# A change to a kernel

A Trainium2 kernel in raw Bass. Each change is traced through the code before it is run; then its result is given, and at the end why.

## The inputs

From the reference program:

~~~python
kernel_name = 'mk_decoder_postln_d4_seqx_r8_2b7f1e'
~~~

The reference program's inputs, by name, type and shape:

~~~text
x: float32 [8, 56, 256]
ctx_512: float32 [8, 1500, 64]
L0_attn_Wq: float32 [256, 2048]
L0_attn_Wk: float32 [256, 1024]
L0_attn_Wv: float32 [256, 1024]
L0_attn_Wg: float32 [256, 8]
L0_attn_Wc: float32 [2048, 256]
L0_attn_bc: float32 [256]
L0_xattn_Wq: float32 [2048, 256]
L0_xattn_w_kc_q: float32 [16, 128, 192]
L0_xattn_w_kc_kv: float32 [16, 128, 64]
L0_xattn_W_qr: float32 [16, 192, 64]
L0_xattn_W_kr: float32 [16, 64, 64]
L0_xattn_Wo: float32 [256, 2048]
L0_ffn_w_router: float32 [256, 128]
L0_ffn_w_gate: float32 [256, 1024]
L0_ffn_w_up: float32 [256, 1024]
L0_ffn_w_down: float32 [128, 256]
L0_ffn_amplitudes: float32 [128, 8, 2]
L0_ffn_expert_scale: float32 [128]
L0_ffn_shared_w_gate: float32 [256, 256]
L0_ffn_shared_w_up: float32 [256, 256]
L0_ffn_shared_w_down: float32 [256, 256]
L1_attn_q_weight: float32 [256, 256]
L1_attn_k_weight: float32 [256, 256]
L1_attn_v_weight: float32 [256, 256]
L1_attn_o_weight: float32 [256, 256]
L1_attn_q_bias: float32 [256]
L1_attn_k_bias: float32 [256]
L1_attn_v_bias: float32 [256]
L1_attn_o_bias: float32 [256]
L1_xattn_Wq: float32 [256, 256]
L1_xattn_Wkv_expand: float32 [512, 64]
L1_xattn_Wout: float32 [256, 256]
L1_ffn_router_w: float32 [16, 256]
L1_ffn_router_bias: float32 [16]
L1_ffn_Wu: float32 [16, 256, 128]
L1_ffn_Wg: float32 [16, 256, 128]
L1_ffn_Wd: float32 [16, 128, 256]
L1_ffn_Su: float32 [1, 256, 256]
L1_ffn_Sg: float32 [1, 256, 256]
L1_ffn_Sd: float32 [1, 256, 256]
L2_attn_q_w: float32 [256, 256]
L2_attn_kv_w: float32 [128, 256]
L2_attn_c_w: float32 [256, 256]
L2_xattn_Wq: float32 [2048, 256]
L2_xattn_w_kc_q: float32 [16, 128, 192]
L2_xattn_w_kc_kv: float32 [16, 128, 64]
L2_xattn_W_qr: float32 [16, 192, 64]
L2_xattn_W_kr: float32 [16, 64, 64]
L2_xattn_Wo: float32 [256, 2048]
L2_ffn_gate_w: float32 [8, 256]
L2_ffn_w_gate: float32 [8, 128, 256]
L2_ffn_w_up: float32 [8, 128, 256]
L2_ffn_w_down: float32 [8, 256, 128]
L2_ffn_sh_gate: float32 [256, 256]
L2_ffn_sh_up: float32 [256, 256]
L2_ffn_sh_down: float32 [256, 256]
L2_ffn_se_gate_w: float32 [1, 256]
L3_attn_norm_w: float32 [256]
L3_attn_wq: float32 [2048, 256]
L3_attn_wk: float32 [2048, 256]
L3_attn_wv: float32 [2048, 256]
L3_attn_wo: float32 [256, 2048]
L3_attn_qA: float32 [16, 256]
L3_attn_qB: float32 [2048, 16]
L3_attn_kA: float32 [16, 256]
L3_attn_kB: float32 [2048, 16]
L3_attn_vA: float32 [16, 256]
L3_attn_vB: float32 [2048, 16]
L3_attn_oA: float32 [16, 2048]
L3_attn_oB: float32 [256, 16]
L3_xattn_Wq: float32 [2048, 256]
L3_xattn_w_kc_q: float32 [16, 128, 192]
L3_xattn_w_kc_kv: float32 [16, 128, 64]
L3_xattn_W_qr: float32 [16, 192, 64]
L3_xattn_W_kr: float32 [16, 64, 64]
L3_xattn_Wo: float32 [256, 2048]
L3_ffn_router_w: float32 [8, 256]
L3_ffn_wg: float32 [8, 256, 176]
L3_ffn_wu: float32 [8, 256, 176]
L3_ffn_wd: float32 [8, 176, 256]
L3_ffn_sg: float32 [256, 352]
L3_ffn_su: float32 [256, 352]
L3_ffn_sd: float32 [352, 256]
~~~

## The kernel

This version passes the check below. Parts that the changes do not touch are left out, as marked.

~~~python
import concourse.bass as bass
from concourse import mybir
from contextlib import ExitStack
F32 = mybir.dt.float32
ALU = mybir.AluOpType
ACT = mybir.ActivationFunctionType
AX = mybir.AxisListType
B, T, D = 8, 56, 256
TP = 64
NT = B * T
J = B // 2
KT = D // 128
# ... lines 13 to 17 left out
        self.handle = handle
        self.base = 0
        self.n = 0
    def next(self):
        self.n += 1
        return self.handle, 1
    def at(self, k):
        return self.base + k
    def last(self):
        return self.base + self.n
class Core:
# ... lines 29 to 49 left out
        self.ps = ctx.enter_context(nc.psum_tensor("ps", [128, 8, 512], F32))
        self.loaded = {}
        self.shared, self.taken = [], 0
    def at(self, off, n, parts=128):
        assert off + n <= ARENA, (off, n)
        return self.arena[0:parts, off:off + n]
    def sem(self, name):
        return Sem(self.ctx.enter_context(self.nc.semaphore(name)))
    def stage_sem(self):
        if self.taken == len(self.shared):
            self.shared.append(self.sem("stage_%d" % self.taken))
        self.taken += 1
        sem = self.shared[self.taken - 1]
        sem.base, sem.n = sem.base + sem.n, 0
        return sem
    def load(self, eng, group, items):
        if group not in self.loaded:
            self.loaded[group] = self.sem("load_" + group)
# ... lines 68 to 86 left out
                halves = [(dst[n], self.dram[name][n]) for n in (slice(0, 112), slice(112, LP))]
            for to, src in halves:
                eng.dma_start(to, src).then_inc(self.loaded[group].handle, 16)
                self.loaded[group].n += 16
class Stage:
    def __init__(self, c, name):
        self.c, self.name = c, name
        c.taken = 0
        self.copied_dve, self.copied_act = c.stage_sem(), c.stage_sem()
        self.dve_chain = c.stage_sem()
        self.act_chain = c.stage_sem()
        self.y_done = c.stage_sem()
        self.var_ready = c.stage_sem()
        self.std_ready = c.stage_sem()
        self.factored = c.stage_sem()
        self.normed_dve = c.stage_sem()
        self.normed_act = c.stage_sem()
        self.x_turned = c.stage_sem()
        self.summed, self.groups, self.by_act = True, [range(J)], [0, 1]
# ... lines 106 to 112 stand in the diff
        if self.copied_dve.base:
            eng.wait_ge(self.copied_dve.handle, self.copied_dve.base)
            eng.wait_ge(self.copied_act.handle, self.copied_act.base)
def keep_busy(c, bank, n, rhs=None, cols=512):
    rhs = c.ctx_feat[:, 0, :] if rhs is None else rhs
    for _ in range(n):
        c.nc.tensor.matmul(c.ps[:, bank, 0:cols], c.ident[:], rhs[:, 0:cols], start=True, stop=True, skip_group_check=True)
def y_of(c, s, j):
    bank, half = s.y[j]
    return c.ps[:, bank, half * D:(half + 1) * D]
def next_residual(c, j):
    bank, half = Y_BANKS[j]
    c.nc.tensor.matmul(c.ps[:, bank, half * D:(half + 1) * D], c.ident[:], c.x_tok[:, j, :], start=half == 0, stop=False,
                       skip_group_check=True)
Y_BANKS = [(0, 0), (0, 1), (1, 0), (1, 1)]
def residual(c, s, js=range(J)):
    for j in js:
        c.nc.tensor.matmul(y_of(c, s, j), c.ident[:], c.x_tok[:, j, :], start=s.y[j][1] == 0, stop=False,
                           skip_group_check=True)
def norm_statistics(c, s, dve, js):
    for j in js:
        dve.wait_ge(s.y_done.handle, s.y_done.at(1 + max(i for i in range(J) if s.y[i][0] == s.y[j][0])))
        if s.summed:
            c.nc.vector.bn_stats(c.stats[:, j, :], y_of(c, s, j)).then_inc(*s.dve_chain.next())
        else:
            c.nc.vector.tensor_tensor(c.x_tok[:, j, :], y_of(c, s, j), c.x_tok[:, j, :], ALU.add).then_inc(*s.dve_chain.next())
            dve.wait_ge(s.dve_chain.handle, s.dve_chain.last())
            c.nc.vector.bn_stats(c.stats[:, j, :], c.x_tok[:, j, :]).then_inc(*s.dve_chain.next())
    dve.wait_ge(s.dve_chain.handle, s.dve_chain.last())
    for j in js:
        c.nc.vector.bn_aggr(c.mv[:, j, :], c.stats[:, j, :]).then_inc(*s.var_ready.next())
def norm_factors(c, s, dve, js):
    a, b = js[0], js[-1] + 1
    dve.wait_ge(s.var_ready.handle, s.var_ready.at(b))
    dve.wait_ge(s.std_ready.handle, s.std_ready.at(s.groups.index(js) + 1))
    c.nc.vector.reciprocal(c.rstd[:, a:b], c.std[:, a:b]).then_inc(*s.dve_chain.next())
    dve.wait_ge(s.dve_chain.handle, s.dve_chain.last())
    if any(j in s.by_act for j in js):
        c.nc.vector.scalar_tensor_tensor(out=c.shift[:, a:b], in0=c.mv[:, a:b, 0], scalar=-1.0, in1=c.rstd[:, a:b],
                                         op0=ALU.mult, op1=ALU.mult).then_inc(*s.factored.next())
def norm_apply(c, s, j):
    c.nc.vector.tensor_scalar(s.dest[:, j, :], y_of(c, s, j) if s.summed else c.x_tok[:, j, :], c.mv[:, j, 0:1],
                              c.rstd[:, j:j + 1], ALU.subtract, ALU.mult).then_inc(*s.normed_dve.next())
# ... lines 156 to 161 stand in the diff
    for js in s.groups if groups is None else groups:
        if not s.stats_first:
            norm_statistics(c, s, dve, js)
        norm_factors(c, s, dve, js)
        for j in js:
            if j not in s.by_act:
                norm_apply(c, s, j)
    if groups is None and not last:
        norm_out(c, s, dve)
def norm_out(c, s, dve):
    for j in range(J):
        if j not in s.by_act:
            dve.wait_ge(s.x_turned.handle, s.x_turned.at(s.order.index(j) + 1))
            if s.rms is not None:
                dve.wait_ge(c.loaded["L3_small"].handle, 16 * 3)
                for k in range(KT):
                    c.nc.vector.tensor_scalar(c.x_feat[:, k, 2 * j:2 * j + 2, :], turned(c, s, j)[:, k], s.rms[:, k:k + 1], None,
                                              ALU.mult).then_inc(*s.copied_dve.next())
                continue
            c.nc.vector.tensor_copy(c.x_feat[:, :, 2 * j:2 * j + 2, :], turned(c, s, j)).then_inc(*s.copied_dve.next())
def norm_scalar(c, s, act, last):
    c.nc.scalar.activation(c.warm[:], c.eps[:], ACT.Sqrt).then_inc(*s.act_chain.next())
    if s.stats_first:
        for js in s.groups:
            a, b = js[0], js[-1] + 1
            act.wait_ge(s.var_ready.handle, s.var_ready.at(b))
            c.nc.scalar.activation(c.std[:, a:b], c.mv[:, a:b, 1], ACT.Sqrt, bias=c.eps[:]).then_inc(*s.std_ready.next())
    for n, js in enumerate(s.groups):
        a, b = js[0], js[-1] + 1
        act.wait_ge(s.var_ready.handle, s.var_ready.at(b))
        if s.stats_first:
            pass
        elif s.rms is None:
            c.nc.scalar.activation(c.std[:, a:b], c.mv[:, a:b, 1], ACT.Sqrt, bias=c.eps[:]).then_inc(*s.std_ready.next())
        else:
            c.nc.scalar.activation(c.std[:, a:b], c.mv[:, a:b, 1], ACT.Sqrt, bias=c.eps2[:, 0:1], scale=1.0 + 1e-6).then_inc(*s.std_ready.next())
            c.nc.scalar.activation(c.std2[:, a:b], c.mv[:, a:b, 1], ACT.Sqrt, bias=c.eps2[:, 1:2], scale=0.25).then_inc(*s.act_chain.next())
        mine = [j for j in js if j in s.by_act]
        if mine:
            act.wait_ge(s.factored.handle, s.factored.at(n + 1))
        for j in mine:
            c.nc.scalar.activation(s.dest[:, j, :], y_of(c, s, j) if s.summed else c.x_tok[:, j, :], ACT.Identity,
                                   bias=c.shift[:, j:j + 1], scale=c.rstd[:, j:j + 1]).then_inc(*s.normed_act.next())
    act.wait_ge(s.std_ready.handle, s.std_ready.last())
    if last:
        return
    act.wait_ge(s.act_chain.handle, s.act_chain.last())
    for j in s.by_act:
        act.wait_ge(s.x_turned.handle, s.x_turned.at(s.order.index(j) + 1))
        if s.rms is not None:
            act.wait_ge(c.loaded["L3_small"].handle, 16 * 3)
            for k in range(KT):
                c.nc.scalar.activation(c.x_feat[:, k, 2 * j:2 * j + 2, :], turned(c, s, j)[:, k], ACT.Copy,
                                       scale=s.rms[:, k:k + 1]).then_inc(*s.copied_act.next())
            continue
        c.nc.scalar.copy(c.x_feat[:, :, 2 * j:2 * j + 2, :], turned(c, s, j)).then_inc(*s.copied_act.next())
def norm_turn(c, s, pe, j):
    done, mates = (s.normed_act, s.by_act) if j in s.by_act else (s.normed_dve, [i for i in range(J) if i not in s.by_act])
    pe.wait_ge(done.handle, done.at(mates.index(j) + 1))
    for k in range(KT):
        t = c.nc.tensor.transpose(c.ps[:, s.turn_at[j], k * 128:(k + 1) * 128], s.dest[:, j, k * 128:(k + 1) * 128], c.ident[:])
# ... lines 223 to 228 stand in the diff
    keep_busy(c, s.idle_bank, 1, None, 256)
    for j in s.order:
        norm_turn(c, s, pe, j)
    if s.ahead:
        for j in range(J):
            next_residual(c, j)
    else:
        keep_busy(c, s.idle_bank, 1, None, 256)
def norm_store(c, s, sp, out):
    rows = out.rearrange("(j h) t d -> h t j d", h=2)
    sp.wait_ge(s.normed_dve.handle, s.normed_dve.at(J - len(s.by_act)))
    sp.wait_ge(s.normed_act.handle, s.normed_act.at(len(s.by_act)))
    stored = s.sem("stored")
    for h in range(2):
        sp.dma_start(rows[h], c.x_tok[h * TP:h * TP + T, :, :]).then_inc(stored.handle, 16)
    sp.wait_ge(stored.handle, stored.at(32))
def valid(ap):
    return ap.rearrange("p (b t) -> p b t", b=B)
# ... lines 247 to 263 left out
def l0_attention(c, prefetch):
# ... lines 265 to 279 left out
    gate = c.at(30464, 1792)
# ... lines 281 to 293 left out
    rotated = s.sem("rotated")
    projected = s.sem("projected")
    out_act = s.sem("copied_act")
    out_dve = s.sem("copied_dve")
    padded, biased = s.sem("padded"), s.sem("biased")
    gates_in, lg_exp, lg_in, lg_ln, masked_in = (s.sem(x) for x in ("gates", "lg_exp", "lg_in", "lg_ln", "masked"))
    diffs, gate_exp, gate_in = s.sem("diffs"), s.sem("gate_exp"), s.sem("gate_in")
    scored, squared, a_in, summed, rs_in, diag_in, spread_mm, rn_in, weighed, y_in, projected_y = (
        s.sem(x) for x in ("scored", "squared", "a_in", "summed", "rs_in", "diag_in", "spread_mm", "rn_in",
# ... lines 303 to 312 left out
    def copy_out(n):
        kind, i = banks[n]
        bank = c.ps[:, 2 + n % 6, :]
        if kind == "k":
            return kT[:, i, :, 0:T], valid(bank[:, 0:NT])
        if kind == "q":
            return qT[:, i, :, :], valid(bank[:, 0:NT])
# ... lines 320 to 358 left out
    def _(pe):
# ... lines 360 to 367 left out
        for n, (kind, i) in enumerate(banks):
# ... lines 369 to 372 left out
            if kind == "context":
                if i == 3:
                    keep_busy(c, 0, 3, wq[:, 0, :])
# ... lines 376 to 391 left out
            if n in GATES_AT:
                i = GATES_AT.index(n)
# ... lines 394 to 460 left out
    def _(act):
# ... lines 462 to 468 left out
        for n in range(1, NB, 2):
            act.wait_ge(projected.handle, projected.at(n + 1))
            nc.scalar.copy(*copy_out(n)).then_inc(*out_act.next())
            if n in GATES_AT:
                i = GATES_AT.index(n)
                act.wait_ge(diffs.handle, diffs.at(i + 1))
                for e in range(2):
                    nc.scalar.activation(gate[:, (2 * i + e) * 448:(2 * i + e + 1) * 448], c.ps[:, e, 0:448],
# ... lines 477 to 493 left out
    def _(dve):
# ... lines 495 to 517 left out
        for n in range(0, NB, 2):
            dve.wait_ge(projected.handle, projected.at(n + 1))
            nc.vector.tensor_copy(*copy_out(n)).then_inc(*out_dve.next())
            if n in ROTATE_AT:
                j = ROTATE_AT.index(n)
# ... lines 523 to 538 left out
        g3 = gate.rearrange("p (a t) -> p a t", t=T)
        nc.vector.tensor_tensor(g3, g3, causal.unsqueeze(1).broadcast_to([128, GH * J, T]), ALU.mult).then_inc(*s.dve_chain.next())
        dve.wait_ge(s.dve_chain.handle, s.dve_chain.last())
        g4 = gate.rearrange("p (g j o t) -> p g j o t", g=GH, j=J, o=1)
# ... lines 543 to 593 left out
def cross_attention(c, name, o, rope, now, prefetch):
    nc, s = c.nc, Stage(c, name)
    s.summed, s.groups, s.by_act = False, [range(0, 3), range(3, 4)], [0, 1]
    s.y, s.turn_at, s.idle_bank, s.order = [(0, 0), (0, 1), (1, 0), (4, 0)], (2, 3, 5, 7), 6, range(J)
# ... lines 598 to 629 left out
    wide_mm, wide_in = [s.sem("wide_mm_%d" % r) for r in range(2)], s.sem("wide_in")
    kz_mm, kz_in, fold_mm, fold_in = s.sem("kz_mm"), s.sem("kz_in"), s.sem("fold_mm"), s.sem("fold_in")
    hk_mm, hk_in, lat_mm, lat_in, wide_act = (s.sem(x) for x in ("hk_mm", "hk_in", "lat_mm", "lat_in", "wide_act"))
    big2_mm, big3_mm, prod2_in, prod3_in, rot2_in, rot3_in = (
        s.sem(x) for x in ("big2_mm", "big3_mm", "prod2_in", "prod3_in", "rot2_in", "rot3_in"))
    scored, lowered, exped, recip, normed = (
        [s.sem(x + "_%d" % e) for e in range(2)] for x in ("scored", "lowered", "exped", "recip", "normed"))
    maxed, turned_lo, turned_hi, d_in, a_in, pv_mm, kept, ct_in, ct_last = (
        s.sem(x) for x in ("maxed", "turned_lo", "turned_hi", "d_in", "a_in", "pv_mm", "kept", "ct_in", "ct_last"))
    cm_mm, padded = s.sem("cm_mm"), s.sem("padded")
    cm_act, cm_dve = s.sem("cm_act"), s.sem("cm_dve")
# ... lines 641 to 671 left out
    def _(sp):
# ... lines 673 to 675 left out
        if not rope:
            sp.wait_ge(wide_in.handle, wide_in.at(4))
# ... lines 678 to 701 left out
    def _(pe):
# ... lines 703 to 706 left out
        def wide(g):
            for i in range(4):
                for e in range(2):
                    for r in range(2):
# ... lines 711 to 714 left out
                        if i == 3 and e == 1:
                            m.then_inc(*wide_mm[r].next())
# ... lines 717 to 725 left out
        def first(h):
# ... lines 727 to 732 left out
        def second(p):
# ... lines 734 to 739 left out
            if p == 0:
                pe.wait_ge(wide_in.handle, wide_in.at(8))
# ... lines 742 to 752 left out
        def third(p):
            pe.wait_ge(wide_in.handle, wide_in.at(4 * (p // 4) + 4))
# ... lines 755 to 764 left out
        def fold_kz(g):
            pe.wait_ge(wide_in.handle, wide_in.at(2 * (g // 2) + 2))
# ... lines 767 to 783 left out
        def folded(p):
            pe.wait_ge(fold_in.handle, fold_in.at(p // 2 + 1))
            if p < 2:
                pe.wait_ge(wide_in.handle, wide_in.at(4))
# ... lines 788 to 793 left out
        def score(i, k):
# ... lines 795 to 805 left out
            for e in range(2):
# ... lines 807 to 811 left out
                elif k == score_order(i)[-1]:
                    m.then_inc(*scored[1].next())
        if rope:
            first(0)
            wide(0)
            first(1)
            pe.wait_ge(wide_in.handle, wide_in.at(4))
            pe.wait_ge(wide_act.handle, wide_act.at(4))
            wide(1)
            for p in range(NH // 2):
                if p == 4:
                    arrived("_next")
                second(p)
                if p < NH // 2 - 1:
                    first(2 * p + 2)
                if p > 0:
                    third(p - 1)
                if p < NH // 2 - 1:
                    first(2 * p + 3)
# ... lines 831 to 841 left out
        else:
            for t in range(8):
                if t < 2:
                    wide(t)
                if t == 1:
                    keep_busy(c, 4, 1, None, 256)
                if 1 <= t <= 4:
                    fold_kz(t - 1)
                if t == 1:
                    keep_busy(c, 4, 1)
                if t == 2:
                    arrived("_next")
                    keep_busy(c, 5, 1)
                if t == 3:
                    keep_busy(c, 5, 1, None, 256)
# ... lines 857 to 918 left out
        for i in range(1, NU):
            for k in range(3):
                score(i, k)
            if i == 1:
                pe.wait_ge(cm_act.handle, cm_act.at(3))
                keep_busy(c, 6, 1)
                keep_busy(c, 6, 1, None, 256)
# ... lines 926 to 937 left out
        for j in range(3):
            norm_turn(c, s, pe, j)
# ... lines 940 to 942 left out
        pe.wait_ge(s.var_ready.handle, s.var_ready.at(J))
        keep_busy(c, s.idle_bank, 1, None, 256)
        norm_turn(c, s, pe, 3)
        next_residual(c, 3)
    @block.scalar
    def _(act):
        s.begin(act)
        nc.scalar.activation(c.warm[:], c.eps[:], ACT.Exp).then_inc(*s.act_chain.next())
        def place(p):
            act.wait_ge(lat_mm.handle, lat_mm.at(p + 1))
            for r in range(2):
                for e in range(2):
                    nc.scalar.copy(q2[e * 64:(e + 1) * 64, :, (2 * p + r + 8 * e) % NH, :],
                                   valid(c.ps[r * 64:(r + 1) * 64, 6 + p % 2, 0:NT])[:, e::2, :]).then_inc(*lat_in.next())
        if rope:
            for h in range(NH):
# ... lines 959 to 962 left out
                if h < 2:
                    act.wait_ge(wide_mm[1].handle, wide_mm[1].at(h + 1))
# ... lines 965 to 987 left out
        def exp(i, e):
            act.wait_ge(lowered[e].handle, lowered[e].at(i + 1))
            if i == 0 and not rope:
                act.wait_ge(wide_in.handle, wide_in.at(4))
# ... lines 992 to 994 left out
        def copy_turned(i, k, r):
            done = turned_hi if r else turned_lo
            act.wait_ge(done.handle, done.at(3 * i + turn_order(i).index(k) + 1))
# ... lines 998 to 1013 left out
    def _(dve):
        s.begin(dve)
        def wide_out(g):
            for r in range(2):
                dve.wait_ge(wide_mm[r].handle, wide_mm[r].at(g + 1))
                nc.vector.tensor_copy(zr[:, g, r], c.ps[0:DH, wide_bank(g, r), :].rearrange("p (i n) -> p i n", i=4)).then_inc(*wide_in.next())
# ... lines 1020 to 1023 left out
        if rope:
            for g in range(2):
                dve.wait_ge(wide_mm[0].handle, wide_mm[0].at(g + 1))
                dve.wait_ge(padded.handle, padded.at(1))
                for to, frm in z_parts(g, 0):
                    nc.vector.tensor_copy(to, frm).then_inc(*wide_in.next())
            for p in range(NH // 2):
# ... lines 1031 to 1042 left out
                big3 = valid(c.ps[:, big3_bank(p), 0:NT])
# ... lines 1044 to 1110 left out
        norm_vector(c, s, dve, False, s.groups[:1])
        keep_last(NU - 1)
        dve.wait_ge(ct_last.handle, ct_last.last())
        norm_vector(c, s, dve, False, s.groups[1:])
        norm_out(c, s, dve)
class Experts:
    def __init__(self, cols, experts, top, chunks, gate_tiles, gate, up, down, downs, router, extra, width, tiles):
        self.cols, self.experts, self.top, self.chunks = cols, experts, top, chunks
        self.hidden, self.gate, self.up, self.down, self.downs = gate_tiles, gate, up, down, downs
        self.router, self.extra, self.width, self.tiles = router, extra, width, tiles
def feed_forward(c, name, f, now, prefetch, store=None, meanwhile=None):
    nc, s = c.nc, Stage(c, name)
    kind, E, last = name[:2], f.experts, store is not None
    mixing = kind == "L0"
    wg = c.at(f.gate, KT * f.hidden).rearrange("p (k n) -> p k n", k=KT)
    wu = c.at(f.up, KT * f.hidden).rearrange("p (k n) -> p k n", k=KT)
# ... lines 1127 to 1132 stand in the diff
    silu = [c.at(W + 1024 + NT * i, NT) for i in range(2)]
    experts = 8 if mixing else f.cols if kind == "L2" else E
    R = (experts + 3) // 4
    combT = c.at(W + 1920, NT)
    wideT = [c.at(W + (1920 + 448 * r if r < 2 else 3680 + 448 * r), NT) for r in range(R)]
    if mixing:
        wideT = wideT[1:] + [c.at(W + 4576, NT)]
        comb = c.at(22256, 512).rearrange("p (j e) -> p j e", j=J)
        mixed = c.at(22000, 256).rearrange("p (r m) -> p r m", r=R)
    else:
        comb = c.at(22000, J * R * 128).rearrange("p (j r m) -> p j r m", j=J, r=R)
    tiles = [c.at(at, NT) for at in f.tiles]
    cand = c.at(W + 2880, J * (E + 8)).rearrange("p (j e) -> p j e", j=J)
    left = c.at(W + 3424, J * (E + 8)).rearrange("p (j e) -> p j e", j=J)
    ex = c.at(W + 3968, J * E).rearrange("p (j e) -> p j e", j=J)
    top8 = c.at(W + 4480, J * 8).rearrange("p (j e) -> p j e", j=J)
    small = c.at(W + 4512, 32)
    mix = c.at(W + 4544, 32)
    logits, expin, exped, comb_in, comb_t, combT_in = (
# ... lines 1152 to 1158 stand in the diff
    def of_chunk(n):
        k = f.chunks[n][2]
        a, b = (min((128 * k + p) // f.width, experts - 1) for p in (0, 127))
        return [(b, 128)] + ([(a, f.width * (a + 1) - 128 * k)] if a != b else [])
    def bank(n):
        return 2 + 3 * (n % 2)
    block = c.block
    @block.sync
    def _(sp):
        s.begin(sp)
        if now:
            c.load(sp, name + "_late", now)
        prefetch(sp)
        if last:
            norm_store(c, s, sp, store)
    @block.gpsimd
    def _(pool):
# ... lines 1176 to 1178 left out
        nc.gpsimd.memset(mixed if mixing else comb, 0.0).then_inc(*padded.next())
        nc.gpsimd.memset(cand[:, :, E:E + 8], -3.0e38).then_inc(*padded.next())
        pool.wait_ge(padded.handle, padded.at(4))
        for i, n in enumerate(weighted):
            if i >= len(tiles):
                pool.wait_ge(hid_in.handle, hid_in.at(weighted[i - len(tiles)] + 1))
            tile = tiles[i % len(tiles)]
            for step, (e, rows) in enumerate(of_chunk(n)):
                pool.wait_ge(wide_in.handle, wide_in.at(e // 4 + 1))
# ... lines 1188 to 1190 left out
                nc.gpsimd.partition_broadcast(tile[0:rows], wideT[e // 4][row:row + 1], channels=rows).then_inc(
                    *(bc_in if step + 1 == len(of_chunk(n)) else bc_half).next())
    @block.tensor
    def _(pe):
# ... lines 1195 to 1197 left out
            for k in range(KT):
                m = nc.tensor.matmul(c.ps[:, 7, j * f.cols:(j + 1) * f.cols], c.x_feat[:, k, 2 * j:2 * j + 2, :],
                                     wr[:, k, :], start=(k == 0), stop=(k == KT - 1))
        m.then_inc(*logits.next())
        def arrived_late():
            if now:
                pe.wait_ge(c.loaded[name + "_late"].handle, 16 * c.expect[name + "_late"])
        def gate_up(n):
            if n - 1 > 0:
                if n - 2 in weighted:
                    pe.wait_ge(prod_in.handle, prod_in.at(weighted.index(n - 2) + 1))
                else:
                    pe.wait_ge(hid_in.handle, hid_in.at(n - 1))
            m_ = f.chunks[n][0]
            for i, w in enumerate((wg, wu)):
# ... lines 1213 to 1218 stand in the diff
                pe.wait_ge(wide_in.handle, wide_in.at(r - 1))
            bank = c.ps[:, 7 - 3 * (r % 2), :]
            if mixing:
                m = nc.tensor.matmul(bank[:, 0:NT], mixed[:, r, :], combT, start=True, stop=True)
            else:
# ... lines 1224 to 1233 stand in the diff
        gate_up(0)
        gate_up(1)
        if mixing:
            down(0)
            gate_up(2)
            down(1)
        pe.wait_ge(comb_in.handle, comb_in.at(1))
        if mixing:
            for j in range(J):
                t = nc.tensor.transpose(c.ps[:, 7, j * 128:(j + 1) * 128], comb[:, j, :], c.ident[:])
            t.then_inc(*comb_t.next())
            gate_up(3)
            pe.wait_ge(combT_in.handle, combT_in.at(1))
        widen(0)
        widen(1)
# ... lines 1249 to 1260 stand in the diff
        s.begin(act)
        act.wait_ge(expin.handle, expin.at(1))
        nc.scalar.activation(ex, ex, ACT.Exp).then_inc(*exped.next())
        act.wait_ge(exped.handle, exped.last())
        if f.cols > E:
            act.wait_ge(expin.handle, expin.at(2))
            nc.scalar.activation(small[:, 24:28].rearrange("p (j o) -> p j o", j=J),
                                      c.ps[:, 7, 0:J * f.cols].rearrange("p (j e) -> p j e", j=J)[:, :, E:E + 1],
                                      ACT.Exp, scale=-1.0).then_inc(*exped.next())
# ... lines 1270 to 1276 stand in the diff
            act.wait_ge(silu_in.handle, silu_in.last())
        norm_scalar(c, s, act, last)
    @block.vector
    def _(dve):
        s.begin(dve)
        V = nc.vector
        dve.wait_ge(c.loaded[name].handle, 16 * c.expect[name])
        dve.wait_ge(padded.handle, padded.at(4))
        spr = lambda ap: ap.unsqueeze(2).broadcast_to([128, J, E])
        if mixing:
            amp = c.at(f.extra, 16)
            scale = c.at(f.extra + 16, 1)
            V.tensor_tensor(amp, amp, amp, ALU.mult).then_inc(*s.dve_chain.next())
            dve.wait_ge(s.dve_chain.handle, s.dve_chain.last())
            V.tensor_reduce(mix[:, 0:8], amp.rearrange("p (k two) -> p k two", two=2), AX.X, ALU.add).then_inc(*s.dve_chain.next())
# ... lines 1292 to 1297 left out
            dve.wait_ge(s.dve_chain.handle, s.dve_chain.last())
            V.tensor_scalar(mix[:, 0:8], mix[:, 0:8], mix[:, 8:9], scale, ALU.mult, ALU.mult).then_inc(*s.dve_chain.next())
            dve.wait_ge(s.dve_chain.handle, s.dve_chain.last())
            V.tensor_copy(mixed.rearrange("p r (g m) -> p r g m", g=4)[:, :, :, 0],
                          mix[:, 0:8].rearrange("p (r g) -> p r g", r=R)).then_inc(*s.dve_chain.next())
            dve.wait_ge(s.dve_chain.handle, s.dve_chain.last())
        def product(n):
            m_ = f.chunks[n][0]
            dve.wait_ge(silu_in.handle, silu_in.at(n + 1))
            sl = silu[n % 2][0:m_]
            V.tensor_tensor(sl, c.ps[0:m_, bank(n) + 1, 0:NT], sl, ALU.mult).then_inc(*prod_in.next())
        def gated(n):
            m_ = f.chunks[n][0]
            dve.wait_ge(silu_in.handle, silu_in.at(n + 1))
            if n - 1 > 0:
                dve.wait_ge(down_mm.handle, down_mm.at(n - 1))
# ... lines 1314 to 1320 stand in the diff
                dve.wait_ge(prod_in.handle, prod_in.at(i + 1))
                dve.wait_ge(bc_in.handle, bc_in.at(i + 1))
                V.tensor_tensor(h, valid(tiles[i % len(tiles)][0:m_]), valid(sl), ALU.mult).then_inc(*hid_in.next())
            else:
                V.tensor_tensor(h, valid(up), valid(sl), ALU.mult).then_inc(*hid_in.next())
            if meanwhile is not None and n >= 2:
                meanwhile(s, dve, n - 2)
        dve.wait_ge(logits.handle, logits.at(1))
        lg = c.ps[:, 7, 0:J * f.cols].rearrange("p (j e) -> p j e", j=J)[:, :, 0:E]
        V.tensor_reduce(small[:, 0:4], lg, AX.X, ALU.max).then_inc(*s.dve_chain.next())
        dve.wait_ge(s.dve_chain.handle, s.dve_chain.last())
        V.tensor_tensor(ex, lg, spr(small[:, 0:4]), ALU.subtract).then_inc(*expin.next())
        dve.wait_ge(expin.handle, expin.last())
        if kind == "L1":
            bias = c.at(f.extra, 16)
            V.tensor_tensor(cand[:, :, 0:E], lg, bias.unsqueeze(1).broadcast_to([128, J, E]), ALU.add).then_inc(*s.dve_chain.next())
            dve.wait_ge(s.dve_chain.handle, s.dve_chain.last())
        elif not mixing:
# ... lines 1339 to 1341 left out
        if mixing:
# ... lines 1343 to 1348 left out
        if mixing:
# ... lines 1350 to 1357 left out
        if mixing:
# ... lines 1359 to 1362 left out
        V.tensor_tensor(ex, cand[:, :, 0:E] if mixing else ex, left[:, :, 0:E], ALU.mult).then_inc(*s.dve_chain.next())
# ... lines 1364 to 1378 left out
        if mixing:
# ... lines 1380 to 1386 left out
        if mixing:
# ... lines 1388 to 1391 left out
        def wide_out(r):
            dve.wait_ge(wide_mm.handle, wide_mm.at(r + 1))
            bank = c.ps[:, 7 - 3 * (r % 2), :]
            V.tensor_copy(valid(wideT[r]), valid(bank[:, 0:NT]) if mixing else
                          bank.rearrange("p (b t) -> p b t", b=B)[:, :, 0:T]).then_inc(*wide_in.next())
        if 0 in weighted:
            product(0)
            wide_out(0)
        for n in range(2 if mixing else 0, N):
            if mixing and n == 2:
# ... lines 1402 to 1404 left out
            if n == 0 and n not in weighted:
                wide_out(0)
            if not mixing and n + 1 < R:
                wide_out(n + 1)
        norm_vector(c, s, dve, last)
class SmallHeads:
    def __init__(self, c, s, base, hd, scale, mask, v_at=None, residual_in=None, part_at=None, k_at=None):
        self.residual_in, self.compact, self.after_first = residual_in, None, None
        s.y, s.turn_at, s.idle_bank = [(2, 0), (2, 1), (3, 0), (4, 0)], (0, 1, 5, 7), 6
        s.groups, s.stats_first = [range(0, 3), range(3, 4)], True
# ... lines 1415 to 1435 left out
        self.freed, self.halved, self.eighths, self.reduced = (s.sem(x) for x in ("freed", "halved", "eighths", "reduced"))
        (self.scored, self.shifted, self.exped, self.turned, self.t_act, self.ctx_mm, self.summed, self.ctx_in,
         self.ctx_t, self.ctxT_in, self.padded, self.q_in, self.k_in, self.v_in) = (s.sem(i) for i in range(14))
# ... lines 1439 to 1460 left out
    def tensor(self, pe, q_steps, k_steps, v_steps):
# ... lines 1462 to 1467 left out
        def scores(g):
            if g == 1:
                keep_busy(c, 6, 2 if self.mask is None else 1)
                pe.wait_ge(self.shifted.handle, self.shifted.at(1))
            k, m_ = divmod(2 * g, self.nm)
# ... lines 1473 to 1480 left out
            elif g > 0:
                pe.wait_ge(freed.handle, freed.at(last))
            for b in range(B):
                for i in range(4):
                    m = nc.tensor.matmul(
                        c.ps[(b % 2) * TP:(b % 2 + 1) * TP, 2 + i, 0:NT]
                        .rearrange("p (e j t) -> p e j t", e=2, t=T)[:, :, b // 2, :],
                        self.q[32 * i:32 * i + 32, k, b, :], self.k[32 * i:32 * i + 32, m_:m_ + 2, k, b, 0:T],
# ... lines 1489 to 1500 left out
        def context(g):
            if g == 0 and v_steps > 0:
                pe.wait_ge(self.v_in.handle, self.v_in.at(v_steps))
            for i in range(4):
                pe.wait_ge(self.t_act.handle, self.t_act.at(4 * g + i + 1))
                for e in range(2):
                    k, m_ = divmod(2 * g + e, self.nm)
                    f = k * 128 + 32 * i + m_ * self.hd
# ... lines 1509 to 1534 left out
        keep_busy(c, 5, 1, None, 256)
    def vector(self, dve):
        c, s, V = self.c, self.s, self.c.nc.vector
# ... lines 1538 to 1586 left out
    def scalar(self, act):
# ... lines 1588 to 1598 left out
        for k in range(KT):
            act.wait_ge(self.ctx_t.handle, self.ctx_t.at(k + 1))
            turned = c.ps[:, 6 + k, :].rearrange("p (b t) -> p b t", b=B)
            if self.compact is not None:
                A.copy(valid(self.compact[:, k * NT:(k + 1) * NT]), turned[:, :, 0:T]).then_inc(*self.ctxT_in.next())
# ... lines 1604 to 1612 left out
CH, CL = NT // 32, 32
# ... lines 1614 to 1617 left out
def quantise(c, s, dve, tm_in, tmax_in, source, src, res, cb, small, cb_in, done):
    V = c.nc.vector
    r3 = res.rearrange("p (n l) -> p n l", l=CL)
    s3 = src.rearrange("p (n l) -> p n l", l=CL)
    N = KT * CH
    f = lambda i: small[:, i * N:(i + 1) * N]
    mx, mn, cmax, sc, inv = (f(i) for i in range(5))
    small_at = 8 * N
# ... lines 1626 to 1631 left out
    spread = lambda ap: ap.unsqueeze(2).broadcast_to([128, N, CL])
    for k in range(KT):
        at = slice(k * CH, (k + 1) * CH)
# ... lines 1635 to 1647 left out
    V.tensor_tensor(tm, cmax[:, 0:CH], cmax[:, CH:N], ALU.max).then_inc(*tm_in.next())
# ... lines 1649 to 1660 left out
    V.scalar_tensor_tensor(out=by_k(sc), in0=by_k(sc), scalar=2.0, in1=thr[:, :, 0].unsqueeze(1).broadcast_to([128, KT, CH]),
                           op0=ALU.mult, op1=ALU.max).then_inc(*s.dve_chain.next())
# ... lines 1663 to 1678 left out
def quantise_weights(c, s, dve, step):
    V = c.nc.vector
# ... lines 1681 to 1688 left out
    elif step == 1:
# ... lines 1690 to 1692 left out
    elif step == 2:
        V.tensor_tensor(wq4, w, wsc[:, 8:16].unsqueeze(2).broadcast_to([128, 8, D]), ALU.mult).then_inc(*s.dve_chain.next())
    elif step == 3:
        V.tensor_scalar(wq4, wq4, MAGIC, MAGIC, ALU.add, ALU.subtract).then_inc(*s.dve_chain.next())
    elif step == 4:
        V.tensor_scalar(wq4, wq4, 7.0, -8.0, ALU.min, ALU.max).then_inc(*s.dve_chain.next())
    elif step == 5:
        V.tensor_tensor(wq4, wq4, wsc[:, 0:8].unsqueeze(2).broadcast_to([128, 8, D]), ALU.mult).then_inc(*s.dve_chain.next())
    dve.wait_ge(s.dve_chain.handle, s.dve_chain.last())
def l1_attention(c, now, prefetch):
# ... lines 1703 to 1706 left out
    W = 15700
    wq4 = c.at(WQ4_AT, 2048).rearrange("p (w n) -> p w n", n=D)
    wqT = c.at(W + 2048, 2048).rearrange("p (w k n) -> p w k n", w=4, k=KT)
    W += 4096
    SRC_AT = W
    src, res, cbx = (c.at(W + i * 2 * NT, 2 * NT) for i in range(3))
    W += 6 * NT
    small = c.at(W, 320)
    cb = c.at(W + 320, 28)
    W += 376
    vT = c.at(W, 1024).rearrange("p (k b t) -> p k b t", k=KT, b=B)
    W += 1024
    biased = s.sem("biased")
    at = SmallHeads(c, s, W, 8, 8 ** -0.5, None, None, biased, part_at=SRC_AT)
    at.compact = src
    resP = at.p.rearrange("p i e t -> p (i e t)")[:, 0:1024].rearrange("p (k b t) -> p k b t", k=KT, b=B)
    cbP = at.p.rearrange("p i e t -> p (i e t)")[:, 1024:2048].rearrange("p (k b t) -> p k b t", k=KT, b=B)
    tm_in, tmax_in, cb_in, cbx_in, cbp_in, quant, wt_mm, wt_in, proj, got, vt_in, v_mm, resp_in = (
        s.sem(x) for x in ("tm_in", "tmax_in", "cb_in", "cbx_in", "cbp_in", "quant", "wt_mm", "wt_in", "proj", "got", "vt_in", "v_mm",
                           "resp_in"))
    x_mm, x_in = s.sem("x_mm"), s.sem("x_in")
# ... lines 1728 to 1768 left out
    def _(pe):
# ... lines 1770 to 1778 left out
        for k in range(KT):
            pe.wait_ge(cbx_in.handle, cbx_in.at(k + 1))
            for n in range(6):
                w_, m_ = (1, 0, 2)[n // 2], n % 2
                nc.tensor.matmul(c.ps[:, 2 + n, 0:NT], wT[:, w_, k, m_ * 128:(m_ + 1) * 128],
                                 cbx[:, k * NT:(k + 1) * NT], start=(k == 0), stop=False, skip_group_check=True)
        pe.wait_ge(quant.handle, quant.at(1))
        for n in range(6):
            w_, m_ = (1, 0, 2)[n // 2], n % 2
            for k in range(KT):
                m = nc.tensor.matmul(c.ps[:, 2 + n, 0:NT], wqT[:, w_, k, m_ * 128:(m_ + 1) * 128],
# ... lines 1790 to 1795 left out
        at.after_first = values
        at.tensor(pe, 2, 2 * at.nm, 4)
        pe.wait_ge(c.loaded["L1_xattn"].handle, 16 * c.expect["L1_xattn"])
        for m_ in range(2):
            m = nc.tensor.matmul(c.ps[:, m_, 0:NT], x_wkv[:, m_ * 128:(m_ + 1) * 128], x_lat[:, :, 0:T], start=True, stop=True)
# ... lines 1801 to 1805 left out
        keep_busy(c, 5, 1, None, 256)
# ... lines 1807 to 1812 left out
        keep_busy(c, 5, 4)
# ... lines 1814 to 1820 left out
    def _(act):
# ... lines 1822 to 1828 left out
        for k in range(KT):
            act.wait_ge(proj.handle, proj.at(2 + k + 1))
            nc.scalar.activation(at.q[:, k, :, 0:T], valid(c.ps[:, 4 + k, 0:NT]), ACT.Identity,
# ... lines 1832 to 1850 left out
        for k in range(KT):
            act.wait_ge(x_mm.handle, x_mm.at(k + 1))
            for m in range(2):
                nc.scalar.activation(x_k[:, m, k, :, 0:T], valid(c.ps[:, k, 0:NT]), ACT.Copy,
# ... lines 1855 to 1862 left out
    def _(dve):
        s.begin(dve)
        V = nc.vector
        dve.wait_ge(c.loaded["L1_attn"].handle, 16 * c.expect["L1_attn"])
        def from_x(k):
            V.tensor_copy(valid(src[:, k * NT:(k + 1) * NT]), c.x_feat[:, k, :, 0:T]).then_inc(*s.dve_chain.next())
# ... lines 1869 to 1873 left out
        for k in range(KT):
            dve.wait_ge(proj.handle, proj.at(k + 1))
            for m in range(at.nm):
                V.tensor_scalar(at.k[:, m, k, :, 0:T], valid(c.ps[:, 2 + k, 0:NT]), bias[:, 2 + k:3 + k],
# ... lines 1878 to 1892 left out
def l1_cross(c, now, prefetch):
# ... lines 1894 to 1897 left out
    at = SmallHeads(c, s, 15360, 16, 0.25, mask, 0, k_at=L1X_K_AT)
    s.turn_at, s.idle_bank, s.ahead = (5, 6, 7, 2), 1, True
    proj = s.sem("proj")
# ... lines 1901 to 1912 left out
    def _(pe):
        s.begin(pe)
        pe.wait_ge(c.loaded["L1_xattn"].handle, 16 * c.expect["L1_xattn"])
        for m_ in range(2):
            for k in range(KT):
                m = nc.tensor.matmul(c.ps[:, 2 + m_, 0:NT], wq[:, k, m_ * 128:(m_ + 1) * 128],
# ... lines 1919 to 1924 left out
    def _(act):
# ... lines 1926 to 1928 left out
        for k in range(KT):
            act.wait_ge(proj.handle, proj.at(k + 1))
            nc.scalar.copy(at.q[:, k, :, 0:T], valid(c.ps[:, 2 + k, 0:NT])).then_inc(*at.q_in.next())
# ... lines 1932 to 1942 left out
def l2_attention(c, now, prefetch):
# ... lines 1944 to 1948 left out
    at = SmallHeads(c, s, 16384, 16, 0.25, mask)
    prod = [c.at(at.end + i * NT, NT) for i in range(2)]
    turned_k = [c.at(at.end + (2 + i) * NT, NT) for i in range(2)]
    proj, rotated = s.sem("proj"), s.sem("rotated")
# ... lines 1953 to 1964 left out
    def _(pe):
        s.begin(pe)
        pe.wait_ge(c.loaded["L2_attn"].handle, 16 * c.expect["L2_attn"])
        for n in range(8):
            w_, m_ = (1 - n // 4) * 2 + n % 2, n // 2 % 2
            for k in range(KT):
                m = nc.tensor.matmul(c.ps[:, n, 0:NT], w[:, w_, k, m_ * 128:(m_ + 1) * 128],
# ... lines 1972 to 1980 left out
        at.after_first = lambda: values(1)
# ... lines 1982 to 1985 left out
    def _(act):
# ... lines 1987 to 1989 left out
        for k in range(KT):
            act.wait_ge(rotated.handle, rotated.at(k + 1))
            for m in range(at.nm):
                nc.scalar.activation(at.k[:, m, k, :, 0:T], valid(turned_k[k]), ACT.Copy,
# ... lines 1994 to 2002 left out
    def _(dve):
        s.begin(dve)
        V = nc.vector
        dve.wait_ge(c.loaded["L2_attn"].handle, 16 * c.expect["L2_attn"])
        for n in range(4):
            dve.wait_ge(proj.handle, proj.at(2 * n + 2))
            for i in range(2):
                V.tensor_tensor(valid(prod[i]), valid(c.ps[:, 2 * n + i, 0:NT]),
# ... lines 2011 to 2015 left out
            else:
                V.tensor_tensor(at.q[:, n - 2, :, 0:T], valid(prod[0]), valid(prod[1]), ALU.add).then_inc(*at.q_in.next())
# ... lines 2018 to 2026 left out
def l3_attention(c, now, prefetch):
# ... lines 2028 to 2035 left out
    W = 16384
    hf = c.x_feat
    q = [c.at(W + 2048 + 512 * i, 512).rearrange("p (b t) -> p b t", b=B) for i in range(2)]
    kk = [c.at(W + 3072 + NT * i, NT).rearrange("p (b t) -> p b t", b=B) for i in range(2)]
    prod = [c.at(W + 3968 + NT * i, NT) for i in range(4)]
    p = [c.at(W + 5760 + 256 * i, 256).rearrange("p (j t) -> p j t", j=J) for i in range(2)]
    pT = [c.at(W + 6272 + 256 * i, 256).rearrange("p (g q) -> p g q", g=2) for i in range(2)]
    small = c.at(W + 6784, 64)
    yT = [c.at(35400 + 512 * i, 512).rearrange("p (b t) -> p b t", b=B) for i in range(2)]
    padded = s.sem("padded")
    doubled = s.sem("doubled")
    lora_in, v_mm, v_act = (s.sem(x) for x in ("lora_in", "v_mm", "v_act"))
    lora_mm = [s.sem("lora_mm_%d" % i) for i in range(4)]
    swapped, turned_in = (s.sem(x) for x in ("swapped", "turned_in"))
    q_mm, k_mm, prod_in, qk_in, scored, shifted, exped, p_in, turned, pt_in, y_mm, y_in, out_mm = (
        s.sem(x) for x in ("q_mm", "k_mm", "prod_in", "qk_in", "scored", "shifted", "exped", "p_in", "turned",
# ... lines 2052 to 2058 left out
    def folded(i, r):
        return lora_in.at(folds.index((i, r)) + 1)
# ... lines 2061 to 2076 left out
    def _(pool):
# ... lines 2078 to 2083 left out
        for n in range(2 * NH):
# ... lines 2085 to 2087 left out
            nc.gpsimd.tensor_tensor(valid(b), valid(b), tab[:, 1, :].unsqueeze(1).broadcast_to([128, B, T]),
                                    ALU.mult).then_inc(*turned_in.next())
            pool.wait_ge(prod_in.handle, prod_in.at(n + 1))
# ... lines 2091 to 2094 left out
            nc.gpsimd.tensor_tensor(dst, valid(a), valid(b), ALU.subtract).then_inc(*qk_in.next())
    @block.tensor
    def _(pe):
# ... lines 2098 to 2124 left out
        keep_busy(c, 6, 1, None, 256)
# ... lines 2126 to 2141 left out
        def qk(h):
            for i, (weights, done) in enumerate(((wq, q_mm), (wk, k_mm))):
                if h > 0:
                    pe.wait_ge(prod_in.handle, prod_in.at(2 * h - 1 + i))
# ... lines 2146 to 2235 left out
    def _(dve):
        s.begin(dve)
        V = nc.vector
# ... lines 2239 to 2253 left out
        def rotate(n):
# ... lines 2255 to 2258 left out
            V.tensor_tensor(valid(prod[2 * i]), valid(c.ps[:, 2 + i, 0:NT]),
                            tab[:, 0, :].unsqueeze(1).broadcast_to([128, B, T]), ALU.mult).then_inc(*prod_in.next())
# ... lines 2261 to 2299 left out
def ffn_loads(c, name, f):
    tag = name[:2] + "f"
    d = {"gate": (tag + "_gate", c.at(f.gate, KT * f.hidden)), "up": (tag + "_up", c.at(f.up, KT * f.hidden)),
         "down": (tag + "_down", c.at(f.down, f.downs * D)), "router": (tag + "_router", c.at(f.router, KT * f.cols))}
# ... lines 2304 to 2308 left out
def decoder_program(nc, dram, out):
    with ExitStack() as ctx:
# ... lines 2311 to 2319 left out
        nothing = lambda sp: None
# ... lines 2321 to 2326 left out
        def stage_l0_ffn():
            def ahead(sp):
                c.load(sp, "L1_attn", L1_ATTN_LOADS(c))
                c.load(sp, "L1_xattn", L1_X_LOADS(c))
                c.load(sp, "L1_ffn", pick(fl["L1_ffn"], "gate", "up"))
            feed_forward(c, "L0_ffn", spec["L0_ffn"], [], ahead, None, lambda s, dve, step: quantise_weights(c, s, dve, step))
        def stage_l1_attn():
            l1_attention(c, [], nothing)
        def stage_l1_x():
            l1_cross(c, [], lambda sp: c.load(sp, "L1_ffn", pick(
                fl["L1_ffn"], "down", "router", "extra")))
        def stage_l1_ffn():
            feed_forward(c, "L1_ffn", spec["L1_ffn"], [], lambda sp: c.load(sp, "L2_attn", L2_ATTN_LOADS(c)))
        def stage_l2_attn():
            def ahead(sp):
# ... lines 2342 to 2344 left out
            l2_attention(c, [], ahead)
        def stage_l2_x():
            cross_attention(c, "L2_xattn", X_AT, True, [], lambda sp: c.load(sp, "L2_ffn", pick(
                fl["L2_ffn"], "gate", "up", "down", "router")))
# ... lines 2349 to 2353 left out
        def stage_l3_x():
            cross_attention(c, "L3_xattn", X3_AT, False, [("L3_xattn_next", pick(x3, "Wq")), ("L3_xattn_last", pick(x3, "kckv", "Wo"))],
                            lambda sp: c.load(sp, "L3_ffn", pick(fl["L3_ffn"], "router", "gate", "up")))
        def stage_l3_ffn():
            feed_forward(c, "L3_ffn", spec["L3_ffn"], pick(fl["L3_ffn"], "down"), nothing, out)
# ... lines 2359 to 2362 left out
def lay_out(i, np):
    f = lambda n: np.asarray(i[n])
    out = {}
    def tiles(w):
# ... lines 2367 to 2393 left out
    out["L0a_Wq"], out["L0a_Wk"], out["L0a_Wv"] = tiles(f("L0_attn_Wq")), tiles(f("L0_attn_Wk")), tiles(f("L0_attn_Wv"))
    out["L0a_Wg"], out["L0a_Wc"] = tiles(f("L0_attn_Wg")), tiles(f("L0_attn_Wc"))
# ... lines 2396 to 2404 left out
    for l in "023":
        g = lambda n: f(f"L{l}_xattn_{n}")
        t = f"L{l}x_"
        if l == "3":
            out[t + "Wq"] = tiles(g("Wq"))
            out[t + "kcqT"] = np.ascontiguousarray(g("w_kc_q").transpose(2, 0, 1).reshape(2, DH, -1).transpose(1, 0, 2).reshape(DH, -1))
        else:
            out[t + "Wq"] = tiles(g("Wq").T)
# ... lines 2413 to 2416 left out
        out[t + "Wo"] = tiles(g("Wo").T)
    cat = lambda parts: tiles(np.concatenate(parts, axis=1))
    out["L0f_gate"] = cat([f("L0_ffn_shared_w_gate"), f("L0_ffn_w_gate")])
    out["L0f_up"] = cat([f("L0_ffn_shared_w_up"), f("L0_ffn_w_up")])
    out["L0f_down"] = tiles(np.concatenate([f("L0_ffn_shared_w_down"), f("L0_ffn_w_down")], 0))
    out["L0f_router"] = tiles(f("L0_ffn_w_router"))
# ... lines 2423 to 2426 left out
    out["L1f_down"] = tiles(np.concatenate([f("L1_ffn_Sd")[0], f("L1_ffn_Wd").reshape(-1, D)], 0))
    out["L1f_router"] = tiles(f("L1_ffn_router_w").T)
# ... lines 2429 to 2434 left out
    out["L2f_down"] = tiles(np.concatenate([f("L2_ffn_w_down").transpose(0, 2, 1).reshape(-1, D), f("L2_ffn_sh_down").T], 0))
    out["L2f_router"] = tiles(np.concatenate([f("L2_ffn_gate_w"), f("L2_ffn_se_gate_w")], 0).T)
# ... lines 2437 to 2440 left out
    out["L3f_down"] = tiles(np.concatenate([f("L3_ffn_sd"), np.zeros((32, D), np.float32),
                                            f("L3_ffn_wd").reshape(-1, D)], 0))
    out["L3f_router"] = tiles(f("L3_ffn_router_w").T)
    out["L3f_spread"] = spread(8, 1408, 176)
    ws = [f(f"L1_attn_{n}_weight") for n in "qkvo"]
    out["L1a_W"] = np.concatenate([tiles(w) for w in ws], 1)
    out["L1a_WT"] = np.concatenate([tiles(w.T) for w in ws], 1)
# ... lines 2448 to 2450 left out
    out["L1x_Wq"], out["L1x_Wout"] = tiles(f("L1_xattn_Wq").T), tiles(f("L1_xattn_Wout").T)
# ... lines 2452 to 2459 left out
    out["L2a_W"] = np.concatenate([tiles(w.T) for w in (qw, swap(qw), kw, swap(kw), vw)], 1)
    out["L2a_Wo"] = tiles(f("L2_attn_c_w").T)
# ... lines 2462 to 2465 left out
    out["L3a_wq"], out["L3a_wk"], out["L3a_wv"] = (tiles(f(f"L3_attn_w{n}").T) for n in "qkv")
    out["L3a_wo"] = tiles(f("L3_attn_wo").T)
# ... lines 2468 to 2495 left out
~~~

## The check

Each version is built for the chip and then run in the instruction-level simulator with its race detector on. The run must end, and the outputs must be finite and agree with the reference within bounds. A version can fail by a data race, a semaphore race, a deadlock, NaN or inf, wrong values, a read of memory that it has not written, or a refusal by the build. The simulator fills memory that was never written with NaN and refuses most reads of bytes that still belong to an earlier tile.

## Change 1, to the kernel above

~~~diff
--- before.py
+++ after.py
@@ -106,7 +106,7 @@
         self.order = (0, 2, 1, 3)
         self.rms, self.rms_ready, self.dest = None, None, c.x_tok
         self.y, self.turn_at, self.idle_bank = Y_BANKS, (2, 3, 5, 6), 7
-        self.ahead, self.stats_first = False, False
+        self.ahead, self.stats_first, self.by_bank = False, False, False
     def sem(self, what):
         return self.c.stage_sem()
     def begin(self, eng):
@@ -156,6 +156,17 @@
 def turned(c, s, j):
     return c.ps[:, s.turn_at[j], 0:D].rearrange("p (k b t) -> p k b t", k=KT, b=2)
 def norm_vector(c, s, dve, last, groups=None):
+    if s.by_bank:
+        first, second = s.groups
+        norm_statistics(c, s, dve, first)
+        norm_factors(c, s, dve, first)
+        norm_statistics(c, s, dve, second)
+        norm_apply(c, s, first[1])
+        norm_factors(c, s, dve, second)
+        norm_apply(c, s, second[1])
+        if not last:
+            norm_out(c, s, dve)
+        return
     if s.stats_first:
         for js in s.groups:
             norm_statistics(c, s, dve, js)
@@ -223,6 +234,18 @@
     t.then_inc(*s.x_turned.next())
 def norm_tensor(c, s, pe, last):
     if last:
+        return
+    if s.by_bank:
+        keep_busy(c, s.idle_bank, 1)
+        for j in s.groups[0]:
+            if j not in s.by_act:
+                pe.wait_ge(s.var_ready.handle, s.var_ready.at(J))
+                keep_busy(c, s.idle_bank, 1, None, 256)
+            norm_turn(c, s, pe, j)
+        keep_busy(c, s.idle_bank, 1, None, 256)
+        for j in s.groups[1]:
+            norm_turn(c, s, pe, j)
+        keep_busy(c, s.idle_bank, 1, None, 256)
         return
     keep_busy(c, s.idle_bank, 1 if s.stats_first else 2)
     pe.wait_ge(s.var_ready.handle, s.var_ready.at(J))
@@ -1127,6 +1150,7 @@
     wd = c.at(f.down, f.downs * D).rearrange("p (h n) -> p h n", n=D)
     wr = c.at(f.router, KT * f.cols).rearrange("p (k n) -> p k n", k=KT)
     W = 16384
+    s.groups, s.by_act, s.order, s.by_bank = [range(0, 2), range(2, 4)], [0, 2], range(J), True
     if kind == "L2":
         s.rms, s.dest = c.at(23900, 2), c.at(W, 1024).rearrange("p (j n) -> p j n", j=J)
     hid = [c.at(W + 512 * i, 512).rearrange("p (b t) -> p b t", b=B) for i in range(2)]
@@ -1152,7 +1176,7 @@
         s.sem(x) for x in ("logits", "expin", "exped", "comb_in", "comb_t", "combT_in"))
     gu_mm, bc_half, bc_in, silu_in, hid_in, down_mm, padded = (
         s.sem(x) for x in ("gu_mm", "bc_half", "bc_in", "silu_in", "hid_in", "down_mm", "padded"))
-    wide_in, wide_mm, prod_in = s.sem("wide_in"), s.sem("wide_mm"), s.sem("prod_in")
+    wide_in, wide_mm, prod_in, gate_mm = (s.sem(x) for x in ("wide_in", "wide_mm", "prod_in", "gate_mm"))
     N = len(f.chunks)
     depth = 3 if kind in ("L0", "L2") else 2
     weighted = [n for n, ch in enumerate(f.chunks) if ch[2] is not None]
@@ -1213,6 +1237,8 @@
                 for k in range(KT):
                     m = nc.tensor.matmul(c.ps[0:m_, bank(n) + i, 0:NT], w[:, k, n * 128:n * 128 + m_],
                                          c.x_feat[:, k, :, 0:T], start=(k == 0), stop=(k == KT - 1))
+                if n == N - 1 and i == 0:
+                    m.then_inc(*gate_mm.next())
             m.then_inc(*gu_mm.next())
         def widen(r):
             if r >= 2:
@@ -1224,10 +1250,10 @@
                 for j in range(J):
                     m = nc.tensor.transpose(bank[:, j * 128:(j + 1) * 128], comb[:, j, r, :], c.ident[:])
             m.then_inc(*wide_mm.next())
-        def down(n):
+        def down(n, js=range(J)):
             pe.wait_ge(hid_in.handle, hid_in.at(n + 1))
             m_, t = f.chunks[n][0], f.chunks[n][1]
-            for j in range(J):
+            for j in js:
                 m = project_out(c, s, j, hid[n % 2][0:m_, 2 * j:2 * j + 2, :], wd[0:m_, t, :], n == N - 1)
             if n < N - 1:
                 m.then_inc(*down_mm.next())
@@ -1249,12 +1275,15 @@
         arrived_late()
         if depth == 3:
             gate_up(4 if mixing else 2)
-        for n in range(2 if mixing else 0, N):
+        for n in range(2 if mixing else 0, N - 2):
             down(n)
             if 2 <= n + 2 < R:
                 widen(n + 2)
             if n + depth < N:
                 gate_up(n + depth)
+        for js in s.groups:
+            down(N - 2, js)
+            down(N - 1, js)
         norm_tensor(c, s, pe, last)
     @block.scalar
     def _(act):
@@ -1270,7 +1299,10 @@
             act.wait_ge(exped.handle, exped.last())
         for n in range(N):
             m_ = f.chunks[n][0]
-            act.wait_ge(gu_mm.handle, gu_mm.at(n + 1))
+            if n == N - 1:
+                act.wait_ge(gate_mm.handle, gate_mm.at(1))
+            else:
+                act.wait_ge(gu_mm.handle, gu_mm.at(n + 1))
             if n - 1 > 0:
                 act.wait_ge(hid_in.handle, hid_in.at(n - 1))
             nc.scalar.activation(silu[n % 2][0:m_], c.ps[0:m_, bank(n), 0:NT], ACT.Silu).then_inc(*silu_in.next())
@@ -1314,7 +1346,14 @@
             up = c.ps[0:m_, bank(n) + 1, 0:NT]
             h = hid[n % 2][0:m_, :, 0:T]
             sl = silu[n % 2][0:m_]
-            if n in weighted:
+            if n == N - 1:
+                i = weighted.index(n)
+                dve.wait_ge(bc_in.handle, bc_in.at(i + 1))
+                V.tensor_tensor(sl, tiles[i % len(tiles)][0:m_], sl, ALU.mult).then_inc(*prod_in.next())
+                dve.wait_ge(prod_in.handle, prod_in.at(i + 1))
+                dve.wait_ge(gu_mm.handle, gu_mm.at(n + 1))
+                V.tensor_tensor(h, valid(up), valid(sl), ALU.mult).then_inc(*hid_in.next())
+            elif n in weighted:
                 i = weighted.index(n)
                 if n > 0:
                     product(n)
~~~

### Trace

1. The hunks, in order.
- `Stage.__init__`: adds `by_bank = False`.
- `norm_vector`: new `by_bank` order; touches `stats`, `mv`, `std`, `rstd`, `shift`, `s.dest`, Y banks 0 and 1.
- `norm_tensor`: new `by_bank` branch; idle bank 7, turn banks (2, 3, 5, 6), `var_ready`.
- `feed_forward`: groups `[0,1]`, `[2,3]`; `by_act = [0, 2]`; `order = range(J)`.
- New semaphore `gate_mm`, incremented on the last gate matmul of chunk N-1.
- `down` takes `js`; the loop ends at N-3; chunks N-2 and N-1 go down group by group.
- ScalarE waits on `gate_mm` for the last Silu.
- `gated(N-1)`: new branch on `sl`, `tiles`, `up`, `h`, `prod_in`, `bc_in`, `gu_mm`.

2. `down_mm` counts. The increment `if n < N - 1: m.then_inc(*down_mm.next())` is outside the `js` loop. `down(N-2, js)` runs twice, so the stage total is (N-2)+2 = N, against N-1 before. Can a wait be met by the wrong increment? `gated(n)` waits `down_mm.at(n - 1)`, largest value N-2 at n = N-1. The calls `down(0..N-3)` give exactly N-2, so that wait still means "down(N-3) finished with `hid[(N-1)%2]`". The two later increments need `hid_in.at(N-1)` and are awaited by nobody. `stage_sem` sets `sem.base + sem.n`, which includes both, so later stages stay aligned.

3. The shortened loop. Trips N-2 and N-1 also held `gate_up(n + depth)` under `n + depth < N`; with depth 2 or 3 this was false on both, so no gate_up is lost. `widen(n + 2)` needed N < R on those trips; R is `(experts + 3) // 4`, and the chunk lists are left out. The last gate_up is issued at n = N-1-depth, which is at most N-3 and inside the loop.

4. Tail order on TensorE: down(N-2,[0,1]), down(N-1,[0,1]), down(N-2,[2,3]), down(N-1,[2,3]). `hid[(N-2)%2]` and `hid[(N-1)%2]` are not rewritten after `gated(N-1)`, so the late reads see the right data. `project_out` is left out; it receives `n == N - 1` and j = 0, 1, 2, 3 still reach the last chunk in that order. `norm_statistics` waits `y_done.at(1 + max(i ...))` over the same bank: 2 for j = 0, 1 and 4 for j = 2, 3. VectorE thus reads bank 0 while TensorE writes only bank 1. Per j the accumulation order N-2 then N-1 is kept.

5. `gate_mm`. For n = N-1, i = 0, `m` is the k = 1 gate matmul; `gu_mm` goes on the k = 1 up matmul, a different instruction. Silu reads `bank(n)` while TensorE writes `bank(n) + 1`: banks 2 and 3, or 5 and 6. One increment meets one wait at 1. One more semaphore is taken from the shared list, which `cross_attention` already draws on more heavily.

6. `gated(N-1)`. Other chunks learn of the up bank through `silu_in`, which followed `gu_mm`. For the last chunk that link is gone; is `up` still ordered? `dve.wait_ge(gu_mm.handle, gu_mm.at(n + 1))` stands before the read of `up`, value N, the last increment. The first multiply waits `silu_in.at(N)` and `bc_in.at(i + 1)`; both operands are SBUF, `[0:m_]` by 448, starting at partition 0. `prod_in`: one increment per weighted chunk, here the (i+1)-th, replacing `product(n)`; the wait at i+1 orders the write of `sl` before its read. The result silu·tile·up equals the former product up to rounding. `weighted.index(N-1)` needs the last chunk weighted; `lay_out` puts shared weights first for L0, L1 and L3, but for L2 it prints `L2f_down` as experts then `sh_down`. L2 has `experts = f.cols` with `se_gate_w` as an extra router column, which points to shared chunks carrying a weight row. The chunk specs are left out.

7. Bank against bank in the norm. VectorE order: stats(bank 0: j0, j1), factors(first), stats(bank 1: j2, j3), apply(1) reading bank 0, factors(second), apply(3) reading bank 1. ScalarE: after `factored.at(1)`, the Identity activation of j0 reads `y_of(c, s, 0)`, bank 0, columns 0:256, 128 partitions; after `factored.at(2)` j2 reads bank 1. In the passing version `by_act = [0, 1]` gave ScalarE bank 0 and VectorE bank 1, with all statistics finished before `factored`. Now each bank is split between the two engines. `s.summed` stays True in `feed_forward`, so both read PSUM.

8. Is apply(1) ordered against ScalarE's j0? Waits on VectorE before apply(1): `y_done.at(4)`, `dve_chain.last()`, and earlier `std_ready.at(1)`, which precedes j0 on ScalarE. None names `normed_act`, nor `std_ready.at(2)`, which comes only in factors(second), after apply(1). ScalarE's j0 waits only on `factored.at(1)`. So the read of bank 0 columns 0:256 by ScalarE and the read of bank 0 columns 256:512 by VectorE have no ordering either way. In time, stats(second) usually separates them.

9. Bank 1. `scalar_tensor_tensor` increments `factored` to 2, and the next VectorE instruction is apply(3), reading bank 1 columns 256:512 with no wait. ScalarE is released by that same increment and reads bank 1 columns 0:256. The two start together. The Trainium skill, "PSUM — Partial Sum Buffer", states that two engines on one bank and quadrant at once collide, reads against reads and disjoint columns included, and that colliding readers get wrong data. Both cover all four quadrants. This pair is unordered in every feed-forward stage, first in `L0_ffn`.

10. Does the printed passing code hold such a pair? In `cross_attention` `summed` is False and the norm reads `x_tok`. In `SmallHeads` j0, j1 sit in bank 2 for ScalarE and j2, j3 in banks 3, 4 for VectorE; the statistics come first. No engine pair shares a Y bank there, which matches the concern of step 9.

11. Remaining waits. `norm_turn` uses `mates.index(j) + 1`: ScalarE j0→1, j2→2; VectorE j1→1, j3→2, matching the increments. `x_turned.at(j + 1)` matches turns 0, 1, 2, 3 into banks 2, 3, 5, 6. TensorE's `var_ready.at(4)` before j1 depends on `y_done.at(4)`, already issued: no cycle. `std_ready.at(1)`, `at(2)` and `factored.at(1)`, `at(2)` each have their increment. ScalarE's second Sqrt reads `mv[:, 2:4]` after `var_ready.at(4)`. `rstd` for apply(1) is ordered by `dve_chain.last()` in factors(first). `norm_store` waits 2 and 2. Keep-busy on bank 7 follows the last `wide_out` through `hid_in.at(N)`.

12. Weighing. Counts, values and liveness close. The one fault in the printed lines is the unordered ScalarE and VectorE reads of Y banks 0 and 1 at disjoint columns, with bank 1 overlapping on practically any schedule. It is met in `L0_ffn`, before the L2 question of step 6 matters at run time, though that one would stop the build. Whether the detector reports a read against a read at disjoint bytes is not given in the printed lines; the check lists bank conflicts among data races. The forecast is a PSUM bank conflict.

Verdict before the run: it fails with a data race (chance of passing: 45 in 100).

### Result

The version failed with a data race.

~~~text
PsumBankConflict: PSUM bank conflict (core 0): DVE READ(ps) and the earlier Activation READ(ps) both use PSUM bank 0, partitions 0-31, and nothing orders them: the earlier instruction is Activation instruction #307 and engine DVE is only synchronized with Activation instructions through #306.
Prior Instruction I-5648 : ACT Activation wait:S[stage_7]>=3 out=[dt.float32@x_tok_set:[[1024, 128], [1, 256]]] in=[dt.float32@ps_set:[[4096, 128], [1, 256]], dt.float32@shift_set:[[4, 128], [1, 1]], dt.float32@rstd_set:[[4, 128], [1, 1]], 0] func=ActivationFunctionType.Identity  update:S[stage_9]++1
Current Instruction I-5825 : DVE TensorScalarPtr out=[dt.float32@x_tok_set+256:[[1024, 128], [1, 256]]] in=[dt.float32@ps_set+256:[[4096, 128], [1, 256]], dt.float32@mv_set+2:[[8, 128], [1, 1]], dt.float32@rstd_set+1:[[4, 128], [1, 1]]] op0=AluOpType.subtract reverse0=False op1=AluOpType.mult reverse1=False apply_transpose=False is_tensor_scalar_addr=False is_scalar_tensor_tensor=False is_tensor_tensor_scan=False negate_second_output=False  update:S[stage_8]++1
~~~

## Trying a fix

Steps 8 and 9 found this: the message's Activation #307 is j0's Identity on bank 0 columns 0:256, and DVE I-5825 is `norm_apply(c, s, first[1])` on columns 256:512. Each VectorE apply must wait for ScalarE's `normed_act` on its bank, so bank 1 needs the same cure.

~~~diff
--- before.py
+++ after.py
@@ -162,6 +162,8 @@
         norm_factors(c, s, dve, first)
         norm_statistics(c, s, dve, second)
+        dve.wait_ge(s.normed_act.handle, s.normed_act.at(1))
         norm_apply(c, s, first[1])
         norm_factors(c, s, dve, second)
+        dve.wait_ge(s.normed_act.handle, s.normed_act.at(2))
         norm_apply(c, s, second[1])
         if not last:
~~~

`normed_act` reaches 1 after j0 and 2 after j2, so each VectorE read follows the ScalarE read of its bank. ScalarE needs only `factored` 1 and 2, each issued before the matching new wait, so no cycle arises. In L2 `s.dest` overlays `hid`, but j0 covers only batches that the first group has consumed, and j1 follows `y_done` 4. A hidden fault in left-out lines remains the risk. Chance of passing: 86 in 100.

The patched version passed the check.

The run confirms that waiting for `normed_act` at 1 and 2 removes the reported pair and lets the later stages pass; the bank 1 wait was not tested alone, and the patched version was not run on a chip. The patch cures the fault and keeps the whole change. It gives up the overlap of the two engines' applies within a bank. `norm_factors` of the second group already followed j = 0 on ScalarE, because its wait for `std_ready.at(2)` is met by a Sqrt that ScalarE runs after that Identity. The try's "ScalarE needs only `factored` 1 and 2" is too short: `norm_scalar` also waits for `var_ready` at 2 and 4. VectorE issues those increments before the first new wait, so there is still no cycle.

## Why change 1 failed

The rule comes from the Trainium skill, "PSUM — Partial Sum Buffer": two engines on one bank and quadrant at once collide, reads against reads and disjoint columns included. Before the change, `[0, 1]` with `Y_BANKS` gave each engine its own bank for the applies, and all statistics preceded `factored`.

A chip would probably be harmed (not run): that page reports status 1004 and wrong reads when accesses overlap. The bank 1 pair follows one `factored` increment, so overlap is likely.

The trace in hindsight. The forecast was right. Steps 7 and 8 decided it. Step 4 is false in "are not rewritten after `gated(N-1)`": for L2, `s.dest` at `W` (1024 wide) is `hid[0]` and `hid[1]`, and the norm writes it. Its conclusion still holds by the printed waits, which the patched version keeps: the j = 0 write covers columns 0:256 of `hid[0]`, which only the downs for j = 0, 1 read, and it follows `y_done.at(2)`; the writes for j = 1, 2, 3 follow `y_done.at(4)`. Step 12 is false in "the check lists bank conflicts among data races": the printed check does not name bank conflicts, and only the result shows it. The result settles that reads at disjoint columns are reported, and that `weighted.index(n)` builds. Steps 3, 4 and 6 rested on left-out chunk lists and `project_out`; the patched version passed with those lines as they are.

To carry over. When a change redistributes which engine reads which slice of a PSUM result, map each slice to its bank and quadrant. Check that accesses by two different engines to one bank and quadrant are ordered by a semaphore, even when both only read disjoint columns.
